# A change to a kernel

A Trainium2 kernel in Tile for eight cores. Each change is traced through the code before it is run; then its result is given, and at the end why.

## The inputs

From the reference program:

~~~python
kernel_name = 'mk_sandwich_d1_jaxref_r8_6a41fa'
~~~

The reference program's inputs, by name, type and shape, before any split over the cores:

~~~text
L0_attn_x: bfloat16 [16, 256, 128]
L0_attn_w_q: bfloat16 [128, 128]
L0_attn_b_q: bfloat16 [128]
L0_attn_w_k: bfloat16 [128, 128]
L0_attn_b_k: bfloat16 [128]
L0_attn_w_v: bfloat16 [128, 128]
L0_attn_b_v: bfloat16 [128]
L0_attn_w_o: bfloat16 [128, 128]
L0_attn_b_o: bfloat16 [128]
L0_ffn_gate_w: bfloat16 [32, 128]
L0_ffn_e_bias: bfloat16 [32]
L0_ffn_up_w: bfloat16 [32, 64, 128]
L0_ffn_down_w: bfloat16 [32, 128, 64]
L0_ffn_shared_up_w: bfloat16 [256, 128]
L0_ffn_shared_down_w: bfloat16 [128, 256]
~~~

## The kernel

This version passes the check below.

~~~python
from concourse import mybir
from concourse.masks import make_identity
AF = mybir.ActivationFunctionType
ALU = mybir.AluOpType
BF = mybir.dt.bfloat16
F32 = mybir.dt.float32
RS8 = 1.0 / (8.0 ** 0.5)
def input_shard_spec():
    return {"L0_attn_x": (("core_a", "core_b", "hbm"), None, None)}
class Emitter:
    def __init__(self, slots):
        self.slots = {k: [0.0] * n for k, n in slots.items()}
        self.nxt = {k: 0 for k in slots}
        self.held = {}
        self.eng = {}
        self.marks = {}
        self.live = []
    def add(self, prio, gen, at=0.0):
        self.live.append([at, prio, gen, None])
        self._advance(self.live[-1])
    def _advance(self, c):
        try:
            c[3] = next(c[2])
        except StopIteration:
            self.live.remove(c)
    def _start(self, c):
        eng, dur, o = c[3]
        t = max(c[0], self.eng.get(eng, 0.0))
        for m in o.get("after", ()):
            if m not in self.marks:
                return None
            t = max(t, self.marks[m])
        for key, pool in o.get("take", ()):
            ring = self.slots[pool]
            v = ring[self.nxt[pool] % len(ring)]
            if v is None:
                return None
            t = max(t, v)
        return t
    def run(self):
        while self.live:
            best = None
            for c in self.live:
                t = self._start(c)
                if t is not None and (best is None or (t, c[1]) < best[0]):
                    best = ((t, c[1]), c)
            (t, _), c = best
            eng, dur, o = c[3]
            for key, pool in o.get("take", ()):
                i = self.nxt[pool] % len(self.slots[pool])
                self.nxt[pool] += 1
                self.slots[pool][i] = None
                self.held[key] = (pool, i)
            end = t + dur
            self.eng[eng] = end
            for key in o.get("give", ()):
                pool, i = self.held.pop(key)
                self.slots[pool][i] = end + 0.1
            for m in o.get("mark", ()):
                self.marks[m] = end + 0.15
            c[0] = t + 0.02 if o.get("go") else end + (0.0 if eng == "-" else 0.15)
            self._advance(c)
def S(eng, dur, **o):
    return (eng, dur, o)
def kernel(tc, ins, outs):
    nc = tc.nc
    out = outs[0]
    with (
        tc.sbuf_pool(name="const", bufs=1) as cp,
        tc.sbuf_pool(name="work", bufs=3) as wp,
        tc.sbuf_pool(name="pts", bufs=4) as pp4,
        tc.psum_pool(name="ps_s", bufs=2) as ps_s,
        tc.psum_pool(name="ps_m", bufs=3) as ps_m,
        tc.psum_pool(name="ps_a", bufs=1) as ps_a,
    ):
        em = Emitter({"mm": 3, "sc": 2, "o": 1, "pt": 4})
        ident = cp.tile([128, 128], BF, name="ident")
        make_identity(nc, ident[:])
        eps = cp.tile([128, 1], F32, name="eps")
        nc.vector.memset(eps[:], 1e-5)
        nc.scalar.preload_act_table_set("natural_log_exp_and_others")
        x = cp.tile([128, 2, 2, 128], BF, name="x")
        nc.sync.dma_start(out=x[:], in_=ins["L0_attn_x"].rearrange("b (p tt) d -> p b tt d", tt=2))
        w4 = [cp.tile([128, 128], BF, name=f"w4_{n}") for n in "qkvo"]
        nc.scalar.dma_start(out=w4[0][:], in_=ins["L0_attn_w_q"][:, :])
        nc.sync.dma_start(out=w4[1][:], in_=ins["L0_attn_w_k"][:, :])
        brow = [cp.tile([1, 128], BF, name=f"br_{n}") for n in "qkvo"]
        nc.scalar.dma_start(out=brow[0][:], in_=ins["L0_attn_b_q"][:].unsqueeze(0))
        nc.sync.dma_start(out=brow[1][:], in_=ins["L0_attn_b_k"][:].unsqueeze(0))
        nc.sync.dma_start(out=w4[2][:], in_=ins["L0_attn_w_v"][:, :])
        nc.sync.dma_start(out=w4[3][:], in_=ins["L0_attn_w_o"][:, :])
        gate_n = cp.tile([32, 128], BF, name="gate_n")
        nc.gpsimd.dma_start(out=brow[2][:], in_=ins["L0_attn_b_v"][:].unsqueeze(0))
        nc.gpsimd.dma_start(out=brow[3][:], in_=ins["L0_attn_b_o"][:].unsqueeze(0))
        nc.gpsimd.dma_start(out=gate_n[:], in_=ins["L0_ffn_gate_w"][:, :])
        dz = cp.tile([128, 512], BF, name="dz")
        nc.vector.memset(dz[:], 0.0)
        onesrow = cp.tile([1, 128], BF, name="onesrow")
        nc.vector.memset(onesrow[:], 1.0)
        mhalf = cp.tile([128, 1], F32, name="mhalf")
        nc.vector.memset(mhalf[:], -0.5)
        WqA = cp.tile([128, 4, 32], BF, name="WqA")
        WqB = cp.tile([128, 4, 32], BF, name="WqB")
        WkA = cp.tile([128, 3, 4, 32], BF, name="WkA")
        WkB = cp.tile([128, 4, 32], BF, name="WkB")
        WvT = cp.tile([128, 128], BF, name="WvT")
        WoT = cp.tile([128, 128], BF, name="WoT")
        for t in (WqA, WqB, WkA, WkB):
            nc.vector.memset(t[:], 0.0)
        brp = cp.tile([1, 6, 4, 32], BF, name="brp")
        nc.vector.memset(brp[:], 0.0)
        for j in range(3):
            nc.vector.memset(brp[:, 2 + j, :, 24 + j:25 + j], 1.0)
        nc.vector.memset(brp[:, 5, :, 8:9], 1.0)
        Va = cp.tile([128, 4, 16, 9], BF, name="Va")
        nc.vector.memset(Va[:, :, :, 8:9], 1.0)
        nc.gpsimd.tensor_copy(out=brp[:, 0, :, 0:24], in_=brow[0][:, 0:96].rearrange("o (g y) -> o g y", g=4))
        nc.gpsimd.tensor_copy(out=brp[:, 1, :, 0:8], in_=brow[0][:, 96:128].rearrange("o (g y) -> o g y", g=4))
        for j in range(3):
            nc.gpsimd.tensor_copy(
                out=brp[:, 2 + j, :, 8 * j:8 * j + 8],
                in_=brow[1][:, 0:96].rearrange("o (g j y) -> o g j y", g=4, j=3)[:, :, j, :])
        nc.gpsimd.tensor_copy(out=brp[:, 5, :, 0:8], in_=brow[1][:, 96:128].rearrange("o (g y) -> o g y", g=4))
        ebias = cp.tile([128, 32], BF, name="ebias")
        nc.gpsimd.dma_start(out=ebias[:], in_=ins["L0_ffn_e_bias"][:].partition_broadcast(128))
        sup_n = cp.tile([128, 2, 128], BF, name="sup_n")
        nc.sync.dma_start(out=sup_n[:], in_=ins["L0_ffn_shared_up_w"].rearrange("(c p) d -> p c d", p=128))
        sdn_n = cp.tile([128, 256], BF, name="sdn_n")
        nc.sync.dma_start(out=sdn_n[:], in_=ins["L0_ffn_shared_down_w"][:, :])
        up_n = [cp.tile([128, 8, 128], BF, name=f"up_n{k}") for k in range(2)]
        dn_n = [cp.tile([128, 16, 64], BF, name=f"dn_n{k}") for k in range(2)]
        upv = ins["L0_ffn_up_w"].rearrange("(c two) i d -> (two i) c d", two=2)
        dnv = ins["L0_ffn_down_w"].rearrange("e h i -> h e i")
        for k in range(2):
            nc.sync.dma_start(out=up_n[k][:], in_=upv[:, 8 * k:8 * k + 8, :])
        for k in range(2):
            nc.sync.dma_start(out=dn_n[k][:], in_=dnv[:, 16 * k:16 * k + 16, :])
        upT = [cp.tile([128, 8, 128], BF, name=f"upT{k}") for k in range(2)]
        dnT = [cp.tile([128, 8, 128], BF, name=f"dnT{k}") for k in range(2)]
        supT = cp.tile([128, 2, 128], BF, name="supT")
        sdnT = cp.tile([128, 2, 128], BF, name="sdnT")
        gateT = cp.tile([128, 32], BF, name="gateT")
        xn = [cp.tile([128, 2, 128], BF, name=f"xn{b}") for b in range(2)]
        xnT = [cp.tile([128, 256], BF, name=f"xnT{b}") for b in range(2)]
        QK = [[cp.tile([128, 256], BF, name=f"QK{i}_{b}") for i in range(6)] for b in range(2)]
        bcol = cp.tile([128, 6], F32, name="bcol")
        mine = cp.tile([128, 4, 128], BF, name="mine")
        Wl = (WqA[:], WqB[:], WkA[:, 0], WkA[:, 1], WkA[:, 2], WkB[:])
        def heat(dst, n=512):
            nc.tensor.matmul(out=dst[:, 0:n], lhsT=dz[:, 0:128], rhs=dz[:, 0:n], start=True, stop=True)
        def mm(shape, dt=F32):
            return ps_m.tile(shape, dt, name="mm")
        def stats(src_list, tag, fine=True):
            n = len(src_list)
            mv = wp.tile([128, n, 2], F32, name=f"mv_{tag}")
            for i, s in enumerate(src_list):
                st = wp.tile([128, 6], F32, name=f"st_{tag}")
                yield S("V", 0.2)
                nc.vector.bn_stats(out=st[:], in_=s)
                yield S("V", 0.08)
                nc.vector.bn_aggr(out=mv[:, i, :], in_=st[:])
            return mv
        def rstd_of(var, n, tag, act):
            r = wp.tile([128, n], F32, name=f"rs_{tag}")
            if act:
                l = wp.tile([128, n], F32, name=f"ln_{tag}")
                yield S("A", 0.19)
                nc.scalar.activation(out=l[:], in_=var, func=AF.Ln, bias=eps[:], scale=1.0)
                yield S("A", 0.1)
                nc.scalar.activation(out=r[:], in_=l[:], func=AF.Exp, scale=-0.5)
            else:
                ve = wp.tile([128, n], F32, name=f"ve_{tag}")
                yield S("G", 0.18)
                nc.gpsimd.tensor_scalar_add(ve[:], var, 1e-5)
                yield S("G", 0.5)
                nc.gpsimd.tensor_tensor(out=r[:], in0=ve[:], in1=mhalf[:, 0:n], op=ALU.pow)
            return r
        def front(b):
            mv = yield from stats([x[:, b, i, :] for i in range(2)], f"l1{b}")
            rstd = yield from rstd_of(mv[:, :, 1], 2, f"l1{b}", True)
            for i in range(2):
                yield S("V", 0.22)
                nc.vector.tensor_scalar(out=xn[b][:, i, :], in0=x[:, b, i, :], scalar1=mv[:, i, 0:1],
                                        scalar2=rstd[:, i:i + 1], op0=ALU.subtract, op1=ALU.mult)
            yield S("P", 0.2, take=[(f"xt{b}", "mm")])
            xt = mm([128, 2, 128], BF)
            for i in range(2):
                nc.tensor.transpose(xt[:, i, :], xn[b][:, i, :], ident[:])
            yield S("V", 0.2, give=[f"xt{b}"], mark=[f"xnT{b}"])
            nc.vector.tensor_copy(out=xnT[b][:], in_=xt[:].rearrange("d i p -> d (i p)"))
            for n, (i, e) in enumerate(zip((0, 2, 3, 4, 1, 5), "VAVAVA" if b == 0 else "VVVVVV")):
                yield S("P", 0.2, take=[((b, "pj", i), "mm")], after=["w_q" if i < 2 else "w_k"], go=True)
                pp = mm([128, 256])
                nc.tensor.matmul(out=pp[:], lhsT=Wl[i].rearrange("d g y -> d (g y)"), rhs=xnT[b][:], start=True, stop=True)
                em.add(1 if b == 0 else 3, evac_qk(b, i, e, pp), em.eng["P"] + 0.2)
        def evac_qk(b, i, e, pp):
            yield S(e, 0.38, give=[(b, "pj", i)], after=["bcol"], mark=[f"qk{b}{i}"])
            if e == "V":
                nc.vector.tensor_scalar_add(QK[b][i][:], pp[:], bcol[:, i:i + 1])
            else:
                nc.scalar.activation(out=QK[b][i][:], in_=pp[:], func=AF.Identity, bias=bcol[:, i:i + 1], scale=1.0)
        def vproj(b):
            yield S("P", 0.3, take=[(b, "mm")], after=[f"xnT{b}", "w_v"])
            vp = mm([128, 2, 128])
            for i in range(2):
                nc.tensor.matmul(out=vp[:, i, :], lhsT=onesrow[:], rhs=brow[2][:], start=True, stop=False)
                nc.tensor.matmul(out=vp[:, i, :], lhsT=xnT[b][:, 128 * i:128 * i + 128], rhs=WvT[:], start=False, stop=True)
            yield S("V", 0.33, give=[b], mark=[f"v{b}"])
            nc.vector.tensor_copy(out=Va[:, 2 * b:2 * b + 2, :, 0:8], in_=vp[:].rearrange("p i (h y) -> p i h y", h=16))
        def weights_q():
            yield S("P", 0.1, take=[("wq", "mm")])
            wt = mm([128, 128], BF)
            nc.tensor.transpose(wt[:], w4[0][:], ident[:])
            yield S("A", 0.13)
            nc.scalar.activation(out=WqA[:, :, 0:24], in_=wt[:, 0:96].rearrange("d (g y) -> d g y", g=4), func=AF.Copy)
            yield S("A", 0.08, give=["wq"], mark=["w_q"])
            nc.scalar.activation(out=WqB[:, :, 0:8], in_=wt[:, 96:128].rearrange("d (g y) -> d g y", g=4), func=AF.Copy)
        def weights_k():
            yield S("P", 0.1, take=[("wk", "mm")])
            wt = mm([128, 128], BF)
            nc.tensor.transpose(wt[:], w4[1][:], ident[:])
            for j in range(3):
                yield S("A", 0.08)
                nc.scalar.activation(
                    out=WkA[:, j, :, 8 * j:8 * j + 8],
                    in_=wt[:, 0:96].rearrange("d (g j y) -> d g j y", g=4, j=3)[:, :, j, :], func=AF.Copy)
            yield S("A", 0.08, give=["wk"], mark=["w_k"])
            nc.scalar.activation(out=WkB[:, :, 0:8], in_=wt[:, 96:128].rearrange("d (g y) -> d g y", g=4), func=AF.Copy)
            yield S("P", 0.3, take=[("bc", "o")])
            bc_ps = ps_a.tile([128, 16, 9], F32, name="o")[:, 0, :]
            for i in range(6):
                nc.tensor.matmul(out=bc_ps[:, i:i + 1], lhsT=brp[:, i, :, :].rearrange("o g y -> o (g y)"),
                                 rhs=onesrow[:, 0:1], start=True, stop=True)
            yield S("A", 0.07, give=["bc"], mark=["bcol"])
            nc.scalar.copy(out=bcol[:], in_=bc_ps[:, 0:6])
        def weights_v():
            yield S("P", 0.1, take=[("wv", "mm")])
            wt = mm([128, 128], BF)
            nc.tensor.transpose(wt[:], w4[2][:], ident[:])
            yield S("V", 0.13, give=["wv"], mark=["w_v"])
            nc.vector.tensor_copy(out=WvT[:], in_=wt[:])
        def weights_f():
            yield S("P", 0.6, take=[("wf", "mm")])
            t = mm([128, 6, 128], BF)
            nc.tensor.transpose(t[:, 5, :], w4[3][:], ident[:])
            for c in range(2):
                nc.tensor.transpose(t[:, c, :], sup_n[:, c, :], ident[:])
                nc.tensor.transpose(t[:, 2 + c, :], sdn_n[:, 128 * c:128 * c + 128], ident[:])
            nc.tensor.transpose(t[:, 4, 0:32], gate_n[:], ident[0:32, 0:32])
            yield S("V", 0.13, mark=["w_o"])
            nc.vector.tensor_copy(out=WoT[:], in_=t[:, 5, :])
            yield S("V", 0.08, mark=["w_g"])
            nc.vector.tensor_copy(out=gateT[:], in_=t[:, 4, 0:32])
            yield S("V", 0.2)
            nc.vector.tensor_copy(out=supT[:], in_=t[:, 0:2, :])
            yield S("V", 0.2, give=["wf"], mark=["w_s"])
            nc.vector.tensor_copy(out=sdnT[:], in_=t[:, 2:4, :])
        def weights_b(name, src, dst, k):
            yield S("P", 0.5, take=[((name, k), "mm")])
            t = mm([128, 8, 128], BF)
            for c in range(8):
                nc.tensor.transpose(t[:, c, :], src[k][:, c, :], ident[:])
            yield S("V", 0.6, give=[(name, k)], mark=[f"{name}{k}"])
            nc.vector.tensor_copy(out=dst[k][:], in_=t[:])
        def hidx(r, slot):
            return 3 * r + slot if slot < 3 else 12 + r
        o_tile = {}
        def attention(u):
            b = u // 2
            Qs = (QK[b][0], QK[b][0], QK[b][0], QK[b][1])
            Ks = (QK[b][2], QK[b][3], QK[b][4], QK[b][5])
            for w, (hf, rp) in enumerate(((0, 0), (0, 1), (1, 0), (1, 1))):
                yield S("P", 0.5, take=[((u, "sc", w), "sc")], go=True,
                        after=[f"qk{b}{i}" for i in ((0, 2, 3) if hf == 0 else (1, 4, 5))])
                sp = ps_s.tile([128, 2, 2, 2, 128], F32, name="sc")
                heat(sp[:, 0].rearrange("p a b c -> p (a b c)"))
                for st in range(2):
                    for si in range(2):
                        for ri in range(2):
                            r, slot = 2 * rp + ri, 2 * hf + si
                            nc.tensor.matmul(out=sp[:, ri, si, st, :], lhsT=Ks[slot][32 * r:32 * r + 32, 128 * st:128 * st + 128],
                                             rhs=Qs[slot][32 * r:32 * r + 32, 128 * (u % 2):128 * (u % 2) + 128], start=True, stop=True)
                em.add(1, wave(u, w, hf, rp, sp), em.eng["P"] + 0.15)
        def wave(u, w, hf, rp, sp):
            b = u // 2
            yield S("A", 0.9, take=[((u, "pt", w), "pt")], give=[(u, "sc", w)])
            pt = pp4.tile([128, 2, 2, 2, 128], BF, name="pt")
            nc.scalar.activation(out=pt[:], in_=sp[:], func=AF.Exp, scale=RS8)
            yield S("P", 0.4, take=[((u, "o"), "o")] if w == 0 else [], after=[f"v{b}"] + ([f"av{u}{w - 1}"] if w else []),
                    give=[(u, "pt", w)], mark=[f"av{u}{w}"])
            if w == 0:
                o_tile[u] = ps_a.tile([128, 16, 9], F32, name="o")
            for ri in range(2):
                for si in range(2):
                    h = hidx(2 * rp + ri, 2 * hf + si)
                    for st in range(2):
                        nc.tensor.matmul(out=o_tile[u][:, h, :], lhsT=pt[:, ri, si, st, :], rhs=Va[:, 2 * b + st, h, :],
                                         start=(st == 0), stop=(st == 1))
        def shared(u, hT, box):
            yield S("P", 0.2, take=[((u, "shp"), "mm")], after=["w_s"])
            shp = mm([128, 2, 128])
            for c in range(2):
                nc.tensor.matmul(out=shp[:, c, :], lhsT=supT[:, c, :], rhs=hT[:], start=True, stop=True)
            shr = wp.tile([128, 2, 128], BF, name="shr")
            yield S("A", 0.27, give=[(u, "shp")])
            nc.scalar.activation(out=shr[:], in_=shp[:], func=AF.Relu)
            shH = wp.tile([128, 2, 128], BF, name="shH")
            yield S("G", 0.63)
            nc.gpsimd.tensor_tensor(out=shH[:], in0=shr[:], in1=shr[:], op=ALU.mult)
            yield S("P", 0.2, take=[((u, "fs"), "mm")])
            fs = mm([128, 128])
            for c in range(2):
                nc.tensor.matmul(out=fs[:], lhsT=shH[:, c, :], rhs=sdnT[:, c, :], start=(c == 0), stop=(c == 1))
            fsb = wp.tile([128, 128], F32, name="fsb")
            yield S("A", 0.16, give=[(u, "fs")], mark=[f"fsb{u}"])
            nc.scalar.activation(out=fsb[:], in_=fs[:], func=AF.Copy)
            box["fsb"] = fsb
        def denom(u, sC, box):
            wsel = wp.tile([128, 32], F32, name="wsel")
            ws = wp.tile([128, 1], F32, name="ws")
            yield S("V", 0.1)
            nc.vector.scalar_tensor_tensor(out=wsel[:], in0=sC[:], scalar=1.0, in1=sC[:], op0=ALU.mult, op1=ALU.mult, accum_out=ws[:])
            wse = wp.tile([128, 1], F32, name="wse")
            yield S("V", 0.07)
            nc.vector.tensor_scalar(out=wse[:], in0=ws[:], scalar1=1e-20, scalar2=0.4, op0=ALU.add, op1=ALU.mult)
            rw = wp.tile([128, 1], F32, name="rw")
            yield S("V", 0.07, mark=[f"rw{u}"])
            nc.vector.reciprocal(rw[:], wse[:])
            box["rw"] = rw
        def chain(u):
            act = u >= 2
            box = {}
            rec = wp.tile([128, 16], F32, name="rec")
            yield S("V", 0.17, after=[f"av{u}3"])
            o_ps = o_tile[u]
            nc.vector.reciprocal(rec[:], o_ps[:, :, 8])
            ob = wp.tile([128, 16, 8], BF, name="ob")
            yield S("V", 0.2, give=[(u, "o")])
            nc.vector.tensor_tensor(out=ob[:], in0=o_ps[:, :, 0:8], in1=rec[:].unsqueeze(2).to_broadcast([128, 16, 8]), op=ALU.mult)
            yield S("P", 0.1, take=[((u, "ot"), "mm")])
            ot = mm([128, 128], BF)
            nc.tensor.transpose(ot[:], ob[:].rearrange("p h y -> p (h y)"), ident[:])
            oT = wp.tile([128, 128], BF, name="oT")
            yield S("V", 0.13, give=[(u, "ot")])
            nc.vector.tensor_copy(out=oT[:], in_=ot[:])
            yield S("P", 0.2, take=[((u, "y"), "mm")], after=["w_o"])
            y = mm([128, 128])
            nc.tensor.matmul(out=y[:], lhsT=onesrow[:], rhs=brow[3][:], start=True, stop=False)
            nc.tensor.matmul(out=y[:], lhsT=oT[:], rhs=WoT[:], start=False, stop=True)
            mv2 = yield from stats([y[:]], "l2")
            rs2 = yield from rstd_of(mv2[:, :, 1], 1, "l2", act)
            w = wp.tile([128, 128], F32, name="w")
            yield S("V", 0.26, give=[(u, "y")])
            nc.vector.scalar_tensor_tensor(out=w[:], in0=y[:], scalar=rs2[:], in1=x[:, u // 2, u % 2, :], op0=ALU.mult, op1=ALU.add)
            em.add(6, residual(u, w, mv2, rs2, box), em.eng["V"])
            mv = yield from stats([w[:]], "l3")
            rstd = yield from rstd_of(mv[:, :, 1], 1, "l3", act)
            hb = wp.tile([128, 128], BF, name="hb")
            yield S("V", 0.26)
            nc.vector.tensor_scalar(out=hb[:], in0=w[:], scalar1=mv[:, 0, 0:1], scalar2=rstd[:], op0=ALU.subtract, op1=ALU.mult)
            yield S("P", 0.1, take=[((u, "ht"), "mm")])
            ht = mm([128, 128], BF)
            nc.tensor.transpose(ht[:], hb[:], ident[:])
            hT = wp.tile([128, 128], BF, name="hT")
            yield S("V", 0.13, give=[(u, "ht")])
            nc.vector.tensor_copy(out=hT[:], in_=ht[:])
            yield S("P", 0.1, take=[((u, "lg"), "mm")], after=["w_g"])
            lg = mm([128, 32])
            nc.tensor.matmul(out=lg[:], lhsT=hT[:], rhs=gateT[:], start=True, stop=True)
            ab = wp.tile([128, 32], F32, name="ab")
            yield S("A", 0.08)
            nc.scalar.activation(out=ab[:], in_=lg[:], func=AF.Abs)
            ea = wp.tile([128, 32], F32, name="ea")
            yield S("A", 0.12)
            nc.scalar.activation(out=ea[:], in_=ab[:], func=AF.Exp, scale=-1.0)
            l0 = wp.tile([128, 32], F32, name="l0")
            yield S("A", 0.12)
            nc.scalar.activation(out=l0[:], in_=ea[:], func=AF.Ln, bias=1.0, scale=1.0)
            nl = wp.tile([128, 32], F32, name="nl")
            yield S("V", 0.1, give=[(u, "lg")])
            nc.vector.scalar_tensor_tensor(out=nl[:], in0=lg[:], scalar=0.0, in1=l0[:], op0=ALU.min, op1=ALU.subtract)
            ss = wp.tile([128, 32], F32, name="ss")
            yield S("A", 0.12)
            nc.scalar.activation(out=ss[:], in_=nl[:], func=AF.Exp, scale=0.5)
            em.add(3, shared(u, hT, box), em.eng["A"])
            sg = wp.tile([128, 32], F32, name="sg")
            yield S("V", 0.1)
            nc.vector.tensor_tensor(out=sg[:], in0=ss[:], in1=ss[:], op=ALU.mult)
            sc = wp.tile([128, 8, 4], F32, name="scb")
            yield S("V", 0.1)
            nc.vector.tensor_tensor(out=sc[:].rearrange("p g k -> p (g k)"), in0=sg[:], in1=ebias[:], op=ALU.add)
            mx = wp.tile([128, 8, 2], F32, name="mx")
            yield S("V", 0.09)
            nc.vector.tensor_tensor(out=mx[:], in0=sc[:, :, 0:2], in1=sc[:, :, 2:4], op=ALU.max)
            g3 = wp.tile([128, 8, 3], F32, name="g3")
            yield S("V", 0.09)
            nc.vector.tensor_tensor(out=g3[:, :, 1:3], in0=sc[:, :, 0:2], in1=sc[:, :, 2:4], op=ALU.add)
            yield S("V", 0.08)
            nc.vector.tensor_tensor(out=g3[:, :, 0], in0=mx[:, :, 0], in1=mx[:, :, 1], op=ALU.add)
            gs = wp.tile([128, 8], F32, name="gs")
            yield S("V", 0.1)
            nc.vector.tensor_reduce(out=gs[:], in_=g3[:], axis=mybir.AxisListType.X, op=ALU.max)
            g8 = wp.tile([128, 8], F32, name="g8")
            yield S("V", 0.08)
            nc.vector.max(out=g8[:], in_=gs[:])
            mk = wp.tile([128, 32], F32, name="mk")
            yield S("V", 0.16)
            nc.vector.scalar_tensor_tensor(out=mk[:].rearrange("p (g k) -> p g k", g=8),
                                           in0=gs[:].unsqueeze(2).to_broadcast([128, 8, 4]), scalar=g8[:, 3:4],
                                           in1=sc[:], op0=ALU.is_ge, op1=ALU.mult)
            t8 = wp.tile([128, 8], F32, name="t8")
            yield S("V", 0.1)
            nc.vector.max(out=t8[:], in_=mk[:])
            sC = wp.tile([128, 32], F32, name="sC")
            yield S("V", 0.16)
            nc.vector.scalar_tensor_tensor(out=sC[:], in0=mk[:], scalar=t8[:, 5:6], in1=ss[:], op0=ALU.is_ge, op1=ALU.mult)
            em.add(5, denom(u, sC, box), em.eng["V"] + 0.5)
            HT = [wp.tile([128, 8, 128], BF, name=f"HT{k}") for k in range(2)]
            for k in range(2):
                g = wp.tile([128, 2, 512], BF, name=f"g{k}")
                for j in range(2):
                    yield S("P", 0.3, take=[((u, "hp", k, j), "mm")], after=[f"w_u{k}"], go=True)
                    hp = mm([128, 8, 64])
                    nc.tensor.matmul(out=hp[:].rearrange("p e i -> p (e i)"), lhsT=hT[:],
                                     rhs=upT[k][:, 4 * j:4 * j + 4, :].rearrange("d c i -> d (c i)"), start=True, stop=True)
                    em.add(2, gate(u, k, j, hp, g, sC), em.eng["P"] + 0.15)
                em.add(2, flip(u, k, g, HT[k]), em.eng["P"])
            yield S("-", 0.0, after=[f"HT{u}0", f"HT{u}1", "w_d0", "w_d1"])
            yield S("P", 0.9, take=[((u, "f"), "mm")])
            f = mm([128, 128])
            for c in range(16):
                nc.tensor.matmul(out=f[:], lhsT=HT[c // 8][:, c % 8, :], rhs=dnT[c // 8][:, c % 8, :], start=(c == 0), stop=(c == 15))
            ft = wp.tile([128, 128], F32, name="ft")
            yield S("V", 0.26, give=[(u, "f")], after=[f"fsb{u}", f"rw{u}", f"x1{u}"])
            nc.vector.scalar_tensor_tensor(out=ft[:], in0=f[:], scalar=box["rw"][:], in1=box["fsb"][:], op0=ALU.mult, op1=ALU.add)
            mv = yield from stats([ft[:]], "l4")
            rstd = yield from rstd_of(mv[:, :, 1], 1, "l4", act)
            z = wp.tile([128, 128], F32, name="z4")
            yield S("V", 0.26)
            nc.vector.tensor_scalar(out=z[:], in0=ft[:], scalar1=mv[:, 0, 0:1], scalar2=rstd[:], op0=ALU.subtract, op1=ALU.mult)
            if u < 3:
                yield S("G", 0.4)
                nc.gpsimd.tensor_tensor(out=mine[:, u, :], in0=z[:], in1=box["x1"][:], op=ALU.add)
            else:
                yield S("V", 0.2)
                nc.vector.tensor_tensor(out=mine[:, u, :], in0=z[:], in1=box["x1"][:], op=ALU.add)
        def residual(u, w, mv2, rs2, box):
            sh = wp.tile([128, 1], F32, name="sh")
            yield S("G", 0.15)
            nc.gpsimd.tensor_tensor(out=sh[:], in0=mv2[:, :, 0], in1=rs2[:], op=ALU.mult)
            x1 = wp.tile([128, 128], F32, name="x1")
            yield S("G", 0.3, mark=[f"x1{u}"])
            nc.gpsimd.tensor_scalar(out=x1[:], in0=w[:], scalar1=sh[:], scalar2=None, op0=ALU.subtract)
            box["x1"] = x1
        def gate(u, k, j, hp, g, sC):
            e0 = 16 * k + 8 * j
            yield S("V", 0.6, give=[(u, "hp", k, j)], mark=[f"g{u}{k}{j}"])
            nc.vector.scalar_tensor_tensor(out=g[:, j, :].rearrange("p (e i) -> p e i", e=8), in0=hp[:], scalar=0.0,
                                           in1=sC[:, e0:e0 + 8].unsqueeze(2).to_broadcast([128, 8, 64]),
                                           op0=ALU.max, op1=ALU.mult)
        def flip(u, k, g, HTk):
            yield S("P", 0.5, take=[((u, "T", k), "mm")], after=[f"g{u}{k}0", f"g{u}{k}1"])
            t = mm([128, 8, 128], BF)
            for c in range(8):
                nc.tensor.transpose(t[:, c, :], g[:, c // 4, 128 * (c % 4):128 * (c % 4) + 128], ident[:])
            yield S("A", 0.9, give=[(u, "T", k)], mark=[f"HT{u}{k}"])
            nc.scalar.activation(out=HTk[:], in_=t[:], func=AF.Square)
        def warmup():
            for i in range(2):
                yield S("P", 2.0, take=[(("wu", i), "sc")])
                sp = ps_s.tile([128, 2, 512], F32, name="sc")
                for j in range(5):
                    heat(sp[:, j % 2, :])
                yield S("-", 0.0, give=[("wu", i)])
        em.add(0, warmup(), 0.3)
        em.add(0, front(0), 2.4)
        em.add(1, weights_q(), 2.8)
        em.add(1, weights_k(), 3.0)
        em.add(2, weights_v(), 3.6)
        em.add(2, vproj(0), 4.0)
        em.add(3, front(1), 3.0)
        em.add(4, vproj(1), 8.0)
        em.add(2, weights_f(), 9.5)
        dn_v = [d[:].rearrange("h (c two) i -> h c (two i)", two=2) for d in dn_n]
        for i, (name, src, dst) in enumerate((("w_u", up_n, upT), ("w_d", dn_v, dnT))):
            for k in range(2):
                em.add(2, weights_b(name, src, dst, k), 11.0 + 3.0 * i + 1.5 * k)
        def attn_all():
            for u in range(4):
                yield from attention(u)
        em.add(0, attn_all(), 5.0)
        for u in range(4):
            em.add(2.5 + 0.01 * u, chain(u), 8.0)
        em.run()
        every = cp.tile([128, 8, 512], BF, name="every")
        with tc.collective(replica_groups=[list(range(8))], shared_outs=[every[:]], sems=1) as cc:
            (recv,) = cc.sems
            inc = cc.remote_dma_broadcast_einops(every[:], mine[:].rearrange("p u d -> p (u d)"), remote_sem=recv, repeat="R p f -> S p R f")
            cc.wait_inc(recv, inc, acquire=[every[:]])
        for b in range(2):
            (nc.sync if b else nc.scalar).dma_start(out=out.rearrange("(r b) (p tt) d -> b p r (tt d)", b=2, tt=2)[b],
                                                    in_=every[:, :, 256 * b:256 * b + 256])
~~~

## The check

Each version is built for the chip and then run in the instruction-level simulator with its race detector on. The run must end, and the outputs must be finite and agree with the reference within bounds. A version can fail by a data race, a semaphore race, a deadlock, NaN or inf, wrong values, a read of memory that it has not written, or a refusal by the build. The simulator fills memory that was never written with NaN and refuses most reads of bytes that still belong to an earlier tile. Tile gives a tile its slot at its first write; tiles of one tag take their slots in the order in which the code first writes them, while other ready work may be reordered; a deadlock over slots is found when the kernel is built.

## Change 1, to the kernel above

~~~diff
--- before.py
+++ after.py
@@ -44,6 +44,8 @@
                 t = self._start(c)
                 if t is not None and (best is None or (t, c[1]) < best[0]):
                     best = ((t, c[1]), c)
+            if best is None:
+                raise RuntimeError(f"emission stuck: {[(c[1], c[3]) for c in self.live]} {self.slots} {self.held}")
             (t, _), c = best
             eng, dur, o = c[3]
             for key, pool in o.get("take", ()):
@@ -67,7 +69,7 @@
     out = outs[0]
     with (
         tc.sbuf_pool(name="const", bufs=1) as cp,
-        tc.sbuf_pool(name="work", bufs=3) as wp,
+        tc.sbuf_pool(name="work", bufs=4) as wp,
         tc.sbuf_pool(name="pts", bufs=4) as pp4,
         tc.psum_pool(name="ps_s", bufs=2) as ps_s,
         tc.psum_pool(name="ps_m", bufs=3) as ps_m,
@@ -426,12 +428,12 @@
                     em.add(2, gate(u, k, j, hp, g, sC), em.eng["P"] + 0.15)
                 em.add(2, flip(u, k, g, HT[k]), em.eng["P"])
             yield S("-", 0.0, after=[f"HT{u}0", f"HT{u}1", "w_d0", "w_d1"])
-            yield S("P", 0.9, take=[((u, "f"), "mm")])
+            yield S("P", 0.9, take=[((u, "f"), "mm")], after=[f"fsb{u}", f"rw{u}", f"x1{u}"])
             f = mm([128, 128])
             for c in range(16):
                 nc.tensor.matmul(out=f[:], lhsT=HT[c // 8][:, c % 8, :], rhs=dnT[c // 8][:, c % 8, :], start=(c == 0), stop=(c == 15))
             ft = wp.tile([128, 128], F32, name="ft")
-            yield S("V", 0.26, give=[(u, "f")], after=[f"fsb{u}", f"rw{u}", f"x1{u}"])
+            yield S("V", 0.26, give=[(u, "f")])
             nc.vector.scalar_tensor_tensor(out=ft[:], in0=f[:], scalar=box["rw"][:], in1=box["fsb"][:], op0=ALU.mult, op1=ALU.add)
             mv = yield from stats([ft[:]], "l4")
             rstd = yield from rstd_of(mv[:, :, 1], 1, "l4", act)
@@ -466,13 +468,15 @@
             yield S("A", 0.9, give=[(u, "T", k)], mark=[f"HT{u}{k}"])
             nc.scalar.activation(out=HTk[:], in_=t[:], func=AF.Square)
         def warmup():
-            for i in range(2):
-                yield S("P", 2.0, take=[(("wu", i), "sc")])
-                sp = ps_s.tile([128, 2, 512], F32, name="sc")
-                for j in range(5):
-                    heat(sp[:, j % 2, :])
-                yield S("-", 0.0, give=[("wu", i)])
-        em.add(0, warmup(), 0.3)
+            yield S("P", 3.4, take=[("wu", "sc")])
+            sp = ps_s.tile([128, 2, 512], F32, name="sc")
+            for j in range(8):
+                heat(sp[:, j % 2, :])
+            for j in range(15):
+                yield S("P", 0.21)
+                heat(sp[:, j % 2, :])
+            yield S("-", 0.0, give=["wu"])
+        em.add(9, warmup(), 0.3)
         em.add(0, front(0), 2.4)
         em.add(1, weights_q(), 2.8)
         em.add(1, weights_k(), 3.0)
~~~

### Trace

1. The hunks in order.
   - `Emitter.run`: a `raise` when no entry can start. Build-time Python only.
   - `work` pool: `bufs` goes from 3 to 4 for every `wp` tag.
   - `chain`, f matmul: the `after` list `fsb`, `rw`, `x1` moves from the V step to the P step that takes the `mm` slot.
   - `warmup`: two `sc` tiles of five heats become one `sc` tile with 8 heats, then 15 single heats as separate steps. Priority goes from 0 to 9 and the key from `("wu", i)` to `"wu"`.

2. The raise. With `best` None the old code failed on `(t, _), c = best`, so this line only renames a failure. The question is whether the new order of emission reaches it. Steps 4 to 6 decide that.

3. Space for `bufs=4`. Per partition `HT0`, `HT1`, `g0`, `g1` take 2048 B each, 8192 B together. `ft`, `w`, `x1`, `fsb`, `z4`, `shr`, `shH` take 512 B each, 3584 B. `ob`, `oT`, `hb`, `hT` take 1024 B, about ten 128 B tiles take 1280 B, and the small ones about 1 KiB. That is near 15 KiB, or 60 KiB for four. `const` is about 45 to 50 KiB with `every` at 8192 B, and `pts` is 4 x 2048 B. About 120 KiB is far below the roughly 208 KiB that the Trainium skill's SBUF page gives as usable. PSUM is unchanged: `sc` 2 x 4 KiB is four banks, `mm` three, `o` one, eight in all.

   Reuse: the chain tags (`w`, `HT0`, `rs_l2`, `fsb` and the rest) are each allocated at most once per u, u = 0..3. Four allocations in four slots never recycle. `st_l10` and `st_l11` are allocated twice each. A slot wait among interleaved chains in `wp` therefore cannot arise.

4. Does the new warm-up starve or wedge the emitter? By hand: `add(9, warmup(), 0.3)` starts at 0.3 on P with dur 3.4 and takes `sc` index 0. P is free at 3.7 and the warm-up's next time is 3.85.
   - `weights_q` (2.8) and `weights_k` (3.0) both wait for 3.7 at priority 1. The list order puts q at 3.7 to 3.8 (`mm` 0), then k at 3.8 to 3.9 (`mm` 1).
   - `weights_v` (3.6, priority 2) goes at 3.9 (`mm` 2). The warm-up at 3.9 loses on priority and runs its first single heat at 4.0 to 4.21. Its next ready time is 4.36.
   - `front(0)`: V from 2.4, A at 3.56 and about 3.94, normalisation from about 4.15, transpose `xt0` near 4.9.

   The warm-up always has its slot and has no `after`, so `_start` returns a number for it at every trip. Later heats are about 0.36 apart plus delays, and the fifteenth ends near 9.5 or somewhat later. The last step `S("-", 0.0, give=["wu"])` pops the string key that was stored at the take, so the lookup matches.

5. `sc` ring with the warm-up still holding index 0. Attention u=0, w=0 takes index 1 once `qk00`, `qk02`, `qk03` are marked. For w=1 the ring index is 2 % 2 = 0, `v is None`, so attention waits. Can the warm-up then fail to finish because attention is stopped? It depends on nothing, so it reaches its give and w=1 proceeds. The cost is only delay.

   In the real program w=1's first write is emitted after the last heat, so the slot release that Tile generates depends on heats that stand earlier in the code. The PE needs nothing later than itself. Tag order by first write is warm-up, w=0, w=1, and matches the takes.

6. `mm` ring: can three holders all wait for something that needs a fourth take? The holders with a foreign condition:
   - `evac_qk` waits for `bcol`, while `pj` holds `mm`. `bcol` needs `wk` to have taken `mm`, and step 4 puts that at 3.8, before any `xt` or `pj`. After that `bcol` needs only A, P and the `o` slot. Attention cannot take `o` first, since its scores need `qk`, which need `bcol`.
   - The f tile. Formerly it held an `mm` slot while `fsb` might still need `shp` and `fs` takes. Now the `after` sits with the take, so the step waits without holding anything.
   - `y`, `lg`, `hp`, `T`, `shp`, `fs`: each holder goes on to A, V or G steps without an `after`.

   No holder waits for another take, so the ring always turns.

7. Are `box["rw"]`, `box["fsb"]`, `box["x1"]` set when ft reads them, with the V step's `after` gone? A mark is written in `run`, and `self._advance(c)` follows in the same trip, executing the instruction and `box["fsb"] = fsb`. No other entry runs between. The f P step starts only once all three marks exist and the V step comes later in the same generator, so the tiles are written in the code before the read. The `mark` keys carry u, as does the list.

8. `o` and `pt`. `o` goes bc, u0, u1 and on, with u's give in `chain(u)` after `av{u}3` and needing no `mm`. `pt` has four slots. Waves are added in order, each after its scores, and the two `sc` slots limit how far ahead they run, so u1's waves cannot take all four before u0's w=3. Exp takes come in wave order, and delaying w=1 delays its followers too.

9. New PE neighbours. Single heats now fall between projections, weight transposes and the w=0 scores. The PSUM page warns that TensorE writes from different row tiles into one bank collide. Each heat writes `sp[:, j % 2, :]`, a bank of the warm-up's own tile, and no other live tile shares it. Within that tile all 23 writes use the same full 128-row array with `start=True`; nobody reads it. j % 2 stays within the two 2 KiB halves, and N = 512 fp32 fits one bank. `dz` is memset before any heat in code, and Tile orders that read.

   Could a heat's `start=True` clear another group's written-bits? The cleared region is the bank it writes. The open accumulations (`vp`, `o`, `y`, `fs`, `f`) live in `ps_m` and `ps_a` banks, so they are untouched.

10. Numbers: no arithmetic changed. The order across chains may shift, yet each chain's operands are its own tiles and `mine[:, u, :]` is disjoint by u. The collective follows `em.run()` as before.

11. Weighing. No fault was found. The riskiest new thing is the warm-up tile held across the start of attention in a two-slot ring; it closes because its steps wait for nothing and `give=["wu"]` follows the last heat. Moving the `after` before the take removes a hold-and-wait. The forecast is a pass, with the remaining doubt on the Tile scheduler's own reordering.

Verdict before the run: it passes the check (chance of passing: 92 in 100).

### Result

The version passed the check.

## Why change 1 passed

A near version deadlocked:

~~~text
concourse.bass_interp.DeadlockException: Deadlock detected!
Tile x1_862 (needed by I-870, InstTensorScalarPtr from kernel.py::455) is waiting for a slot of tag 'x1' (without tag= or offset=, a tile's tag is its name) of pool 'work' (bufs=3); all of that tag's slots are held by x1_753, x1_799, x1_810.
Tile hT_935 (needed by I-946, InstTensorCopy from kernel.py::368) is waiting for a slot of tag 'hT' (without tag= or offset=, a tile's tag is its name) of pool 'work' (bufs=3); all of that tag's slots are held by hT_813, hT_845, hT_865.
If the tiles on a line above must be live at the same time, raise bufs= for their tag or give some of them another tag.
[cut]
~~~

From that version to this one:

~~~diff
--- before.py
+++ after.py
@@ -70,5 +70,5 @@
     with (
         tc.sbuf_pool(name="const", bufs=1) as cp,
-        tc.sbuf_pool(name="work", bufs=3) as wp,
+        tc.sbuf_pool(name="work", bufs=4) as wp,
         tc.sbuf_pool(name="pts", bufs=4) as pp4,
         tc.psum_pool(name="ps_s", bufs=2) as ps_s,
~~~

Each chain writes tags such as `x1` and `hT` once. `for u in range(4)` runs four chains, so each of these tags gets four tiles. An `x1` tile stays held until its last reader, the add into `mine[:, u, :]` with `in1=box["x1"][:]`. An `hT` tile stays held until the gate logits, the shared-expert matmuls and the `hp` matmuls have read it.

With `bufs=4` each of the four tiles has its own slot, so no chain waits for another to release one. That is where the kernel could most easily have broken.

With `bufs=3` the fourth tile of each tag must wait. The message shows this: `x1_862` waits while `x1_753`, `x1_799`, `x1_810` hold the slots, and `hT_935` waits behind three held `hT` tiles. The only differing line is `tc.sbuf_pool(name="work", bufs=4)`.

The cycle's remaining edges are cut from the message. Likely the emitted order puts the fourth chain's writes ahead of reads that would free an earlier tile. The kernel before the change also had `bufs=3` and passed. Its emission order, with two short warm-up tiles, likely let the first chain's readers come early enough; no run isolates that.

The deciding rule, from the message and the code: tiles of one tag that must be live together need that many slots.

On a chip. No chip run of this version is shown, and a pass in the simulator leaves that open.

The trace in hindsight. Step 3 decided it: "Four allocations in four slots never recycle" is the property whose loss deadlocks the near version. Step 4 is false in at least three figures, because it left out contests for V. `front(1)`, ready at 3.0, takes V from 3.18 to 3.38, so the last `bn_aggr` of `front(0)` starts at 3.38 and its first A step at 3.61, not 3.56; its second A step starts no earlier than 3.95. The V step of `weights_v` then runs from 4.19 to 4.32, so the normalisation starts no earlier than 4.32, not "about 4.15", and the transpose comes after 5.0, not "near 4.9". No conclusion of the trace rests on these figures. Step 11 named the warm-up tile in the two-slot ring as "The riskiest new thing", but the run shows that the fatal risk in this version's emission order was `work` at three slots. The pass settles the remaining doubt about the build's slot scheduling for this emission order.

To carry over. When a change alters the order in which interleaved chains are emitted, compare the tiles per tag with the pool's `bufs`; where every chain can hold one such tile at once, give the tag one slot per chain.
